# A change to a kernel

A Trainium2 kernel in Tile. Each change is traced through the code before it is run; then its result is given, and at the end why.

## The inputs

From the reference program:

~~~python
kernel_name = 'mk_gnn_ffn_d2_gnn_r8_2711c7'
~~~

The reference program's inputs, by name, type and shape:

~~~text
x: float32 [12500, 256]
src: int32 [212500]
dst: int32 [212500]
L0_gnn_W: float32 [256, 256]
L0_gnn_att_src: float32 [4, 64]
L0_gnn_att_dst: float32 [4, 64]
L0_gnn_bias: float32 [256]
L0_ffn_Wr: float32 [256, 8]
L0_ffn_br: float32 [8]
L0_ffn_W1: float32 [8, 256, 256]
L0_ffn_b1: float32 [8, 256]
L0_ffn_g1: float32 [8, 256]
L0_ffn_be1: float32 [8, 256]
L0_ffn_m1: float32 [8, 256]
L0_ffn_v1: float32 [8, 256]
L0_ffn_W2: float32 [8, 256, 256]
L0_ffn_b2: float32 [8, 256]
L0_ffn_g2: float32 [8, 256]
L0_ffn_be2: float32 [8, 256]
L0_ffn_m2: float32 [8, 256]
L0_ffn_v2: float32 [8, 256]
L0_ffn_Wo: float32 [8, 256, 256]
L0_ffn_bo: float32 [8, 256]
L1_gnn_W: float32 [256, 256]
L1_gnn_att_src: float32 [8, 32]
L1_gnn_att_dst: float32 [8, 32]
L1_gnn_bias: float32 [256]
L1_gnn_gamma: float32 [256]
L1_gnn_beta: float32 [256]
L1_ffn_W_gat: float32 [256, 16]
L1_ffn_att_src: float32 [4, 4]
L1_ffn_att_dst: float32 [4, 4]
L1_ffn_b_gat: float32 [16]
L1_ffn_ln_gamma: float32 [16]
L1_ffn_ln_beta: float32 [16]
L1_ffn_W1: float32 [4, 256, 512]
L1_ffn_b1: float32 [4, 512]
L1_ffn_W2: float32 [4, 512, 256]
L1_ffn_b2: float32 [4, 256]
L1_ffn_edge_index: int32 [2, 131072]
~~~

## The kernel

This version passes the check below. Parts that the changes do not touch are left out, as marked.

~~~python
from contextlib import ExitStack
import concourse.bass as bass
import concourse.tile as tile
from concourse import mybir
from concourse.bass import ds
F32 = mybir.dt.float32
F32R = mybir.dt.float32r
BF16 = mybir.dt.bfloat16
I32 = mybir.dt.int32
AF = mybir.ActivationFunctionType
ALU = mybir.AluOpType
AX = mybir.AxisListType
PSUM = bass.MemoryType.PSUM
DRAM = bass.MemoryType.DRAM
N = 12500
D = 256
P = 128
NT = 125
NTILE = N // NT
NPAIR = NTILE // 2
E0 = 212500
R0, C0 = 125, 1700
EG = 131072
RG, CG = 128, 1024
T0 = 18
TG = 17
NTG = 66
NTH = 104
FP = 64
BP = 2560
# ... lines 31 to 33 left out
def window(ap, dims):
    return bass.AP(ap.tensor, ap.offset, dims, runtime_checks=ap.runtime_checks)
class Graph:
    def __init__(self, H, W, T, E, blk, nblk):
        self.H, self.W, self.T, self.E = H, W, T, E
        self.C = W // H
        self.ROW = W + 2 * H
        self.blk, self.nblk = blk, nblk
        self.eps_den = None
# ... lines 43 to 45 left out
def _build(ctx, tc, nc, d, out, stop, force_slow):
    v, s, pe, gp, sy = nc.vector, nc.scalar, nc.tensor, nc.gpsimd, nc.sync
    s.preload_act_table_set("natural_log_exp_and_others")
    cp = ctx.enter_context(tc.tile_pool(name="const", bufs=1))
    dr = ctx.enter_context(tc.tile_pool(name="dram", bufs=1, space=DRAM))
    g0 = Graph(4, D, T0, E0, SB0, E0 // SB0)
    g1 = Graph(8, D, T0, E0, SB0, E0 // SB0)
    g2 = Graph(4, 16, TG, EG, SBG, EG // SBG)
    g0.tab = dr.tile([N, g0.ROW], F32, name="tab0")
    g1.tab = dr.tile([N, g1.ROW], F32, name="tab1")
    g2.tab = dr.tile([N, g2.ROW], F32, name="tab2")
    g0.srcp = g1.srcp = dr.tile([E0 + BP], I32, name="srcp0")
    g0.dlp = g1.dlp = dr.tile([FP + E0 + BP], BF16, name="dlp0")
    g2.srcp = dr.tile([EG + BP], I32, name="srcp2")
    g2.dlp = dr.tile([FP + EG + BP], BF16, name="dlp2")
# ... lines 61 to 63 left out
    g2.dsti = dst2
    x2d = dr.tile([N, D], F32, name="x2d")
    x3d = dr.tile([N, D], F32, name="x3d")
# ... lines 67 to 69 left out
    ident = cp.tile([P, P], F32, name="ident")
    anti = cp.tile([P, P], F32, name="anti")
    identb = cp.tile([P, P], BF16, name="identb")
# ... lines 73 to 75 left out
    gp.iota(iorow_i, pattern=[[1, P]], base=0, channel_multiplier=0)
    gp.iota(iocol_i, pattern=[[1, 1]], base=0, channel_multiplier=1)
# ... lines 78 to 101 left out
    def attw(pool, g, name, w, asrc, adst):
        H, W = g.H, g.W
        wc = pool.tile([P, 2, g.ROW], F32, name=f"wc{name}")
        sy.dma_start(wc[:, :, 0:W], w.rearrange("(k p) c -> p k c", p=P))
        with tc.tile_pool(name=f"attw{name}", bufs=1) as tp:
# ... lines 107 to 109 left out
            for k in range(2):
                for q in range(2):
                    pr = tp.tile([P, W], F32, name=f"pr{k}{q}")
# ... lines 113 to 117 left out
    def pads(g, pp):
        pi = pp.tile([P, BP // P], I32, name="pi")
        pb = pp.tile([P, FP], BF16, name="pb")
# ... lines 121 to 135 left out
    def row_starts(g, pp, pps, df, rows, cols, nt, name):
# ... lines 137 to 140 left out
        pr = pps.tile([P, 512], F32, name="mm")
# ... lines 142 to 156 left out
        pr2 = pps.tile([P, 512], F32, name="mm")
# ... lines 158 to 166 left out
        mx = pp.tile([1, 2], F32, name="mx")
# ... lines 168 to 175 left out
    with tc.tile_pool(name="pre0", bufs=1) as pp, tc.tile_pool(name="pre0p", bufs=1, space=PSUM) as pps:
# ... lines 177 to 203 left out
    g2.rpi = cp.tile([1, NTH], I32, name="rpi2")
    def sort_steps(pp, pps):
# ... lines 206 to 223 left out
        cur = [ka, kb]
# ... lines 225 to 236 left out
                pt = pps.tile([P, 512], F32, name="mm")
# ... lines 238 to 286 left out
    def rstd_of(sp, var, eps, name):
        sh = list(var.shape)
        vp = sp.tile(sh, F32, name=f"vp{name}")
        v.tensor_scalar(vp, var, eps, None, ALU.add)
        y = sp.tile(sh, F32, name=f"ry{name}")
        s.activation(y, vp, AF.Ln)
        s.activation(y, y, AF.Exp, scale=-0.5)
        t = sp.tile(sh, F32, name=f"rt{name}")
        if sh[1] == 1:
            v.scalar_tensor_tensor(t, y, vp, y, ALU.mult, ALU.mult)
        else:
            v.tensor_tensor(t, y, vp, ALU.mult)
            v.tensor_tensor(t, t, y, ALU.mult)
        v.tensor_scalar(t, t, -0.5, 1.5, ALU.mult, ALU.add)
        v.tensor_tensor(y, y, t, ALU.mult)
        return y
    def layernorm(sp, xt, name):
        n = xt.shape[0]
        st = sp.tile([n, 6], F32, name=f"bst{name}")
        v.bn_stats(st, xt)
        mv = sp.tile([n, 2], F32, name=f"bmv{name}")
        v.bn_aggr(mv, st)
        y = rstd_of(sp, mv[:, 1:2], 1e-5, name)
        xn = sp.tile([n, D], F32, name=f"xn{name}")
        v.tensor_scalar(xn, xt, mv[:, 0:1], y, ALU.subtract, ALU.mult)
        return xn
    def turned(pm, xn):
        pt = pm.tile([P, 2, NT], F32, name="mm")
        for k in range(2):
            pe.transpose(pt[:, k, :], xn[:, k * P : (k + 1) * P], ident[:NT, :NT])
        return pt
    def table(sp, pm, g, wc, xT, i):
        pt = pm.tile([P, 512], F32, name="mm")
        for k in range(2):
            pe.matmul(pt[:NT, : g.ROW], xT[:, k, :], wc[:, k, :], start=(k == 0), stop=(k == 1))
        row = sp.tile([NT, g.ROW], F32, name="row", bufs=1)
        s.copy(row, pt[:NT, : g.ROW])
        sy.dma_start(g.tab[ds(i * NT, NT), :], row)
    def load_own(sp, g, i, bufs=None, name="own"):
        own = sp.tile([NT, g.ROW], F32, name=name, bufs=bufs)
# ... lines 327 to 339 stand in the diff
            self.Q = [k.tile([P, 2, H, T], F32, name=f"Q{q}") for q in range(2)]
            self.z = [k.tile([P, 3 * H], F32, name=f"z{q}") for q in range(2)]
            self.fz = [k.tile([P, 3 * H], BF16, name=f"fz{q}") for q in range(2)]
            self.S = [k.tile([2 * H, P + 1], F32, name=f"S{q}") for q in range(2)]
            for q in range(2):
                v.memset(self.Q[q], NEG)
                v.memset(self.z[q], 0.0)
                v.memset(self.fz[q], 0.0)
                v.memset(self.S[q], NEG)
# ... lines 349 to 355 stand in the diff
            if self.next == len(self.chunks):
                return
            i, q = self.chunks[self.next]
            self.next += 1
            if q == 0:
                self.m[i] = self.pre(i)
            m, g = self.m[i], self.g
            H, T, W = g.H, g.T, g.W
            t0, n = self.cols[q]
            R = self.r.tile([P, self.ch, g.ROW], F32, name="R")
            for t in range(n):
                gp.indirect_dma_start(
                    out=R[:, t, :], out_offset=None, in_=g.tab[:, :],
                    in_offset=bass.IndirectOffsetOnAxis(ap=m["idx"][:, t0 + t : t0 + t + 1], axis=0))
            asc = m["asc"]
            s.copy(asc[:, 0, :, t0 : t0 + n], R[:, 0:n, W : W + H].rearrange("p t h -> p h t"))
# ... lines 372 to 377 stand in the diff
            par = i % 2
            m = dict(i=i, R=[])
            idx = w.tile([P, T + 1], I32, name="idx", bufs=3)
            v.tensor_copy(idx[0:1, T : T + 1], g.rpi[0:1, i : i + 1])
            st = sy.value_load(idx[0:1, T : T + 1], min_val=0, max_val=g.E)
            sy.dma_start(idx[:, 0:T], g.srcp[ds(st, P * T)].rearrange("(p t) -> p t", t=T))
            dlw = w.tile([P, T + 2], BF16, name="dlw")
# ... lines 385 to 391 stand in the diff
            v.tensor_copy(prs[:, 0, :], a)
            v.tensor_tensor(r1, a, prs[:, 0, :], ALU.subtract)
            v.tensor_copy(prs[:, 1, :], r1)
            v.tensor_tensor(prs[:, 2, :], r1, prs[:, 1, :], ALU.subtract)
            oht = drow.rearrange("p (e t) -> p e t", t=T)
            v.tensor_scalar(oht, oht, iocol[:NT, par : par + 1], None, ALU.is_equal)
            aos = w.tile([P, 2, H, T], F32, name="aos")
            if self.wide:
                ao = self.pm.tile([P, 512], F32, name="mm")
                ao = ao[:, : T * 6 * H].rearrange("p (t q a) -> p t q a", t=T, q=3)
                for t in range(T):
                    pe.matmul(ao[:, t], oht[:, :, t], prs, start=True, stop=True)
                av = [ao[:, :, q, :].rearrange("p t (a h) -> p a h t", a=2) for q in range(3)]
                s.copy(aos, av[0])
                for q in (1, 2):
                    for a2 in range(2):
                        v.tensor_tensor(aos[:, a2], aos[:, a2], av[q][:, a2], ALU.add)
            else:
                ao = self.pm.tile([P, 512], F32, name="mm")
                ao = ao[:, : T * 2 * H].rearrange("p (t a) -> p t a", t=T)
                for t in range(T):
                    for q in range(3):
                        pe.matmul(ao[:, t, :], oht[:, :, t], prs[:, q, :], start=(q == 0), stop=(q == 2))
                s.copy(aos, ao.rearrange("p t (a h) -> p a h t", a=2))
            nb = w.tile([P, T + 1], F32, name="nb")
            v.tensor_tensor(nb, dlw[:, 1 : T + 2], dlw[:, 0 : T + 1], ALU.not_equal)
            v.tensor_scalar(nb, nb, NEG, None, ALU.mult)
            nbm = w.tile([P, T], F32, name="nbm")
            v.tensor_scalar(nbm, nb[:, 0:T], -1.0, NEG, ALU.mult, ALU.add)
            Q, fz = self.Q[par], self.fz[par]
            v.tensor_copy(Q[:, 0, :, 1:T], nb[:, 1:T].unsqueeze(1).to_broadcast([P, H, T - 1]))
            v.tensor_copy(Q[:, 1, :, 1:T], nb[:, T - 1 : 0 : -1].unsqueeze(1).to_broadcast([P, H, T - 1]))
            fm = w.tile([P, 2, T], F32, name="fm")
            v.tensor_tensor_scan(fm[:, 0, :], nb[:, 0:T], zeros[:, :T], 0.0, ALU.add, ALU.min)
            v.tensor_tensor_scan(fm[:, 1, :], nb[:, T:0:-1], zeros[:, :T], 0.0, ALU.add, ALU.min)
            ib = w.tile([P, 1], F32, name="ib")
            v.tensor_reduce(ib, nb[:, 1:T], AX.X, ALU.min)
            v.tensor_tensor(
                fz.rearrange("p (a h) -> p a h", h=H)[:, 0:3:2, :],
                nb[:, 0 : T + 1 : T].unsqueeze(2).to_broadcast([P, 2, H]),
                ib.unsqueeze(2).to_broadcast([P, 2, H]), ALU.add)
            pc = self.pc.tile([P, 2 * P + 2 * H], F32, name="pc")
            pe.matmul(pc[: 2 * H, 0:P], fz[:, 0 : 2 * H], identb, start=True, stop=False)
            pe.matmul(pc[: 2 * H, 0:P], fz[:, H : 3 * H], antib, start=False, stop=True)
            fs = w.tile([2 * H, P], BF16, name="fs")
            s.copy(fs, pc[: 2 * H, 0:P])
            es = w.tile([P, H, T], F32, name="es")
            v.tensor_tensor(es, aos[:, 0], aos[:, 1], ALU.add)
# ... lines 440 to 446 stand in the diff
            H, T, W, ROW = g.H, g.T, g.W, g.ROW
            par = m["i"] % 2
            Q, z, S = self.Q[par], self.z[par], self.S[par]
            aos, fm, fs, pc, es, asc = (m[k] for k in ("aos", "fm", "fs", "pc", "es", "asc"))
            v.tensor_copy(asc[:, 1], asc[:, 0, :, ::-1])
            sc = w.tile([P, 2, H, T], F32, name="sc")
            v.tensor_tensor_scan(
                sc.rearrange("p a h t -> p (a h t)"), Q.rearrange("p a h t -> p (a h t)"),
                asc.rearrange("p a h t -> p (a h t)"), NEG, ALU.add, ALU.max)
            v.tensor_copy(z.rearrange("p (a h) -> p a h", h=H)[:, 0:3:2, :], sc[:, :, :, T - 1])
            pe.matmul(pc[: 2 * H, P : 2 * P], z[:, 0 : 2 * H], ident, start=True, stop=False)
            pe.matmul(pc[: 2 * H, P : 2 * P], z[:, H : 3 * H], anti, start=False, stop=True)
            v.tensor_tensor_scan(S[:, 1 : P + 1], fs, pc[: 2 * H, P : 2 * P], NEG, ALU.add, ALU.max)
            srv = w.tile([2 * H, P], F32, name="srv")
            s.copy(srv, S[:, P - 1 :: -1])
# ... lines 462 to 468 stand in the diff
            v.tensor_tensor(sc, sc, e2, ALU.max)
            seg = w.tile([P, H, T], F32, name="seg")
            v.tensor_tensor(seg, sc[:, 0], sc[:, 1, :, ::-1], ALU.max)
            v.tensor_tensor(seg, seg, aos[:, 0], ALU.max)
            v.tensor_tensor(seg, seg, aos[:, 1], ALU.add)
            v.scalar_tensor_tensor(seg, seg, 0.2, seg, ALU.mult, ALU.max)
            v.tensor_tensor(e2[:, 0], asc[:, 0], aos[:, 1], ALU.add)
# ... lines 476 to 499 stand in the diff
                for t in range(n):
                    pe.matmul(U[:NT], oh[:, t, :], R[:, t, :], start=(t0 + t == 0), stop=(t0 + t == T - 1))
                self.gather()
                yield
            return U[:NT], m["own"]
    class SlowPools:
        def __init__(self, c):
            self.w = c.enter_context(tc.tile_pool(name="sw", bufs=1))
            self.p = c.enter_context(tc.tile_pool(name="sp", bufs=1, space=PSUM))
            k = c.enter_context(tc.tile_pool(name="sk", bufs=1))
            self.base = k.tile([P, 1], F32, name="base")
    def slow_ranges(g, c, name):
        k = c.enter_context(tc.tile_pool(name="srk", bufs=1))
        rng = k.tile([1, 2 * NTH], I32, name=f"rng{name}")
        nb, blk = g.nblk, g.blk
        rows = R0 if g is not g2 else RG
        per = nb // rows
        with tc.tile_pool(name="sr", bufs=1) as pp, tc.tile_pool(name="srp", bufs=1, space=PSUM) as pps:
            di = pp.tile([rows, per, blk], I32, name="di")
# ... lines 519 to 521 left out
            for q, op in enumerate((ALU.max, ALU.min)):
                bm = pp.tile([rows, per], F32, name=f"bm{q}")
                v.tensor_reduce(bm, df, AX.X, op)
                sy.dma_start(bmm[q, 0:nb].rearrange("(p a) -> p a", a=per), bm)
            b1 = pp.tile([NTH, nb], F32, name="b1")
            b2 = pp.tile([NTH, nb], F32, name="b2")
# ... lines 528 to 544 left out
            for q in range(2):
                pr = pps.tile([1, NTH], F32, name="pr")
# ... lines 547 to 549 left out
    def agg_slow(sl, g, i, rng, own):
        H, W, ROW, C, B = g.H, g.W, g.ROW, g.C, g.blk
# ... lines 552 to 556 left out
        acc = w.tile([NT, ROW], F32, name="acc")
        v.memset(acc, 0.0)
        def block(e):
# ... lines 560 to 563 left out
            R = w.tile([B, ROW], F32, name="sR")
# ... lines 565 to 570 left out
            oh = w.tile([B, NT], F32, name="soh")
            v.tensor_scalar(oh, iorow[:B, :NT], rel, None, ALU.is_equal)
            return R, oh
        with tc.For_i(lo, hi, 1) as e:
            R, oh = block(e)
            ohm = w.tile([B, NT], F32, name="ohm")
            v.tensor_scalar(ohm, oh, -NEG, NEG, ALU.mult, ALU.add)
            for h in range(H):
                X = w.tile([B, NT], F32, name="X")
# ... lines 580 to 582 left out
                mx = w.tile([NT, 1], F32, name="smx")
# ... lines 584 to 591 left out
        es = w.tile([NT, H], F32, name="es")
# ... lines 593 to 595 left out
        s.activation(acc[:, W + H : ROW], es, AF.Exp)
        with tc.For_i(lo, hi, 1) as e:
            R, oh = block(e)
            pt = sl.p.tile([NT, B], F32, name="px")
            pe.transpose(pt, oh, ident[:B, :B])
            ohT = w.tile([NT, B], F32, name="ohT")
            v.tensor_copy(ohT, pt)
            pa = sl.p.tile([B, 2 * H], F32, name="pa")
            pe.matmul(pa, ohT, adm, start=True, stop=True)
            ee = w.tile([B, H], F32, name="ee")
            v.tensor_tensor(ee, R[:, W : W + H], pa[:, 0:H], ALU.add)
            v.scalar_tensor_tensor(ee, ee, 0.2, ee, ALU.mult, ALU.max)
            v.tensor_tensor(ee, ee, pa[:, H : 2 * H], ALU.subtract)
            v.tensor_scalar(ee, ee, 0.0, None, ALU.min)
            s.activation(R[:, W : W + H], ee, AF.Exp)
            Rh = R[:, 0:W].rearrange("p (h c) -> p h c", h=H)
            v.tensor_tensor(Rh, Rh, R[:, W : W + H].unsqueeze(2).to_broadcast([B, H, C]), ALU.mult)
            pu = sl.p.tile([NT, W + H], F32, name="spu")
            pe.matmul(pu, oh, R[:, 0 : W + H], start=True, stop=True)
            v.tensor_tensor(acc[:, 0 : W + H], acc[:, 0 : W + H], pu, ALU.add)
        return acc
    def normalised(sp, g, U, own, y=None):
        H, W, ROW, C = g.H, g.W, g.ROW, g.C
        dw = sp.tile([NT, 2 * H], F32, name="dw")
        s.copy(dw, U[:, W:ROW])
        ws = sp.tile([NT, H], F32, name="ws")
# ... lines 622 to 629 stand in the diff
        yv = y.rearrange("p (h c) -> p h c", h=H)
        v.tensor_tensor(yv, own[:, 0:W].rearrange("p (h c) -> p h c", h=H), ws.unsqueeze(2).to_broadcast([NT, H, C]), ALU.mult)
        v.tensor_tensor(y, y, U[:, 0:W], ALU.add)
        v.tensor_tensor(yv, yv, tot.unsqueeze(2).to_broadcast([NT, H, C]), ALU.mult)
        return y
    def split(eng, hi, lo, x):
        s.copy(hi, x)
        eng.tensor_tensor(lo, x, hi, ALU.subtract)
    def mm3(ps, wh, wl, xh, xl, first, last):
        pe.matmul(ps, wh, xh, start=first, stop=False)
        pe.matmul(ps, wh, xl, start=False, stop=False)
        pe.matmul(ps, wl, xh, start=False, stop=last)
    E8 = 8
    wA = ctx.enter_context(ExitStack())
    wp = wA.enter_context(tc.tile_pool(name="wp", bufs=1))
    WF = []
    for n in ("W1", "W2", "Wo"):
        WF.append((wp.tile([P, E8, 2, D], F32R, name=f"{n}h"), wp.tile([P, E8, 2, D], F32R, name=f"{n}l")))
    Wrh = wp.tile([P, 2, E8], F32R, name="Wrh")
    Wrl = wp.tile([P, 2, E8], F32R, name="Wrl")
    bo = wp.tile([E8, D], F32, name="bo")
    sy.dma_start(bo, d["L0_ffn_bo"])
    bias0 = bcast(wp, "bias0", d["L0_gnn_bias"], D)
# ... lines 653 to 655 left out
    with ExitStack() as c0:
        k0 = c0.enter_context(tc.tile_pool(name="k0", bufs=1))
        sp = c0.enter_context(tc.tile_pool(name="p0", bufs=2))
        pm = c0.enter_context(tc.tile_pool(name="p0p", bufs=2, space=PSUM))
        pw = c0.enter_context(tc.tile_pool(name="p0w", bufs=1, space=PSUM))
        wc0 = attw(k0, g0, "0", d["L0_gnn_W"], d["L0_gnn_att_src"], d["L0_gnn_att_dst"])
        def ffn0_weights():
            wr = k0.tile([P, 2, E8], F32, name="wr")
            sy.dma_start(wr, d["L0_ffn_Wr"].rearrange("(k p) e -> p k e", p=P))
            split(v, Wrh, Wrl, wr)
            for l in "12":
# ... lines 667 to 679 left out
                sb = wp.tile([P, 16], F32, name=f"shift{l}")
# ... lines 681 to 683 left out
            for l, n in enumerate(("W1", "W2", "Wo")):
                wf = k0.tile([P, E8, 2, D], F32, name="wf")
                sy.dma_start(wf, d[f"L0_ffn_{n}"].rearrange("e (k p) c -> p e k c", p=P))
                if l < 2:
                    sb = k0.tile([P, E8, D], F32, name="sbb")
# ... lines 689 to 695 left out
        GR = 4
        work = ffn0_weights()
        for q in range(NTILE // GR):
            x4 = sp.tile([NT, GR, D], F32, name="x4")
            sy.dma_start(x4, d["x"][ds(q * GR * NT, GR * NT), :].rearrange("(a p) c -> p a c", p=NT))
            st = sp.tile([NT, GR, 6], F32, name="st4")
            mv = sp.tile([NT, GR, 2], F32, name="mv4")
# ... lines 703 to 717 left out
                    pt = pm.tile([P, 512], F32, name="pr")
# ... lines 719 to 726 left out
        for _ in work:
            pass
    def softmax8(sp, lg):
        mx = sp.tile([NT, 1], F32, name="gmx")
        v.tensor_reduce(mx, lg, AX.X, ALU.max)
        v.tensor_scalar(mx, mx, -1.0, None, ALU.mult)
        ex = sp.tile([NT, E8], F32, name="gex", bufs=4)
        sm = sp.tile([NT, 1], F32, name="gsm")
        s.activation(ex, lg, AF.Exp, bias=mx, accum_out=sm)
# ... lines 736 to 738 left out
    def phase1_edges(sp, pm, pr, agg):
        xh = sp.tile([P, 2, 2 * NT], F32R, name="xh")
        xl = sp.tile([P, 2, 2 * NT], F32R, name="xl")
        x1, gw = [], []
        for k in range(2):
            i = pr * 2 + k
            kk = slice(k * NT, (k + 1) * NT)
            xt = sp.tile([NT, D], F32, name="xt")
            sy.dma_start(xt, d["x"][ds(i * NT, NT), :])
            U, own = yield from agg(i)
# ... lines 749 to 756 left out
            pg = pm.tile([P, 512], F32, name="mm")
# ... lines 758 to 763 left out
            pw = pm.tile([P, 512], F32, name="mm")
            pe.transpose(pw[:E8, :NT], w, ident[:NT, :NT])
            wT = sp.tile([E8, NT], F32, name="wT")
            s.copy(wT, pw[:E8, :NT])
            pb = pm.tile([P, 512], F32, name="mm")
# ... lines 769 to 772 left out
    def phase1_experts(sp, pm, xh, xl, x1, gw):
        def hidden(e, l, hh, hl):
            wh, wl = WF[l]
            ps = pm.tile([P, 2, 2 * NT], F32, name="mm")
            hf = sp.tile([P, 2, 2 * NT], F32, name="hf")
            for j in range(2):
                jj = slice(j * P, (j + 1) * P)
                for c in range(2):
                    mm3(ps[:, j], wh[:, e, c, jj], wl[:, e, c, jj], hh[:, c, :], hl[:, c, :], c == 0, c == 1)
                s.activation(hf[:, j], ps[:, j], AF.Relu, bias=shifts[l][:, 2 * e + j : 2 * e + j + 1])
            nh = sp.tile([P, 2, 2 * NT], F32R, name="hh", bufs=4)
            nl = sp.tile([P, 2, 2 * NT], F32R, name="hl", bufs=4)
            split(v, nh, nl, hf)
            return nh, nl
        def outer(e, hh, hl):
            wh, wl = WF[2]
            for k in range(2):
                kk = slice(k * NT, (k + 1) * NT)
                po = pm.tile([P, 512], F32, name="mm")
                for c in range(2):
                    mm3(po[:NT, :D], hh[:, c, kk], hl[:, c, kk], wh[:, e, c, :], wl[:, e, c, :], c == 0, c == 1)
                v.scalar_tensor_tensor(x1[k], po[:NT, :D], gw[k][:, e : e + 1], x1[k], ALU.mult, ALU.add)
        h1, h2 = {}, {}
        for e in range(E8 + 2):
            if e < E8:
                h1[e] = hidden(e, 0, xh, xl)
            if 1 <= e <= E8:
                h2[e - 1] = hidden(e - 1, 1, *h1.pop(e - 1))
            if e >= 2:
                outer(e - 2, *h2.pop(e - 2))
            yield
    def phase1_rows(sp, pm, pr, x1):
        for k in range(2):
            i = pr * 2 + k
            sy.dma_start(x2d[ds(i * NT, NT), :], x1[k])
            xn = layernorm(sp, x1[k], "a")
            xTk = sp.tile([P, 2, NT], F32, name="xTk", bufs=1)
            s.copy(xTk, turned(pm, xn))
            yield
            table(sp, pm, g1, wc1, xTk, i)
            yield
    def done(gen):
        while True:
            try:
                next(gen)
            except StopIteration as e:
# ... lines 819 to 827 stand in the diff
            u = agg_slow(sl, g, i, rng, own)
            v.tensor_scalar(sl.base, sl.base, float(NT), None, ALU.add)
            return u, own
            yield
        return f
    fl0 = nc.values_load(flag0[0:1, 0:1], min_val=0, max_val=1)
    with tc.If(fl0 > 0) as cmp:
        with ExitStack() as c:
            sp = c.enter_context(tc.tile_pool(name="s1", bufs=2))
            pm = c.enter_context(tc.tile_pool(name="pm1", bufs=2, space=PSUM))
            pf = c.enter_context(tc.tile_pool(name="pf1", bufs=3, space=PSUM))
            ed = Edges(c, pm, g0, NTILE, 3, 10, True, 1)
            state = {}
            none = iter(())
            for pr in range(NPAIR + 2):
                ed_ = phase1_edges(sp, pm, pr, ed.sums) if pr < NPAIR else none
                ex = phase1_experts(sp, pf, *state[pr - 1]) if 1 <= pr <= NPAIR else none
                ro = phase1_rows(sp, pm, pr - 2, state.pop(pr - 2)[2]) if pr >= 2 else none
                state[pr] = woven((ed_, 18, 0.0, 0.9), (ex, 10, 0.0, 1.0), (ro, 4, 0.0, 0.4))[0]
    with cmp.Else():
        with ExitStack() as c:
            rng = slow_ranges(g0, c, "0")
            sl = SlowPools(c)
            sp = c.enter_context(tc.tile_pool(name="s1", bufs=2))
            pm = c.enter_context(tc.tile_pool(name="pm1", bufs=3, space=PSUM))
            v.memset(sl.base, 0.0)
            with tc.For_i(0, NPAIR, 1) as pr:
                st = done(phase1_edges(sp, pm, pr, stepped(sl, g0, rng)))
# ... lines 856 to 858 left out
    def dump(xd):
        with tc.tile_pool(name="dbg", bufs=2) as sp:
# ... lines 861 to 866 left out
    E4 = 4
    w1 = ctx.enter_context(tc.tile_pool(name="w1", bufs=1))
    V1 = [w1.tile([P, E4, 2, 512], F32R, name=f"V1{q}") for q in "hl"]
    V2 = [w1.tile([P, E4, 4, D], F32R, name=f"V2{q}") for q in "hl"]
    b2 = w1.tile([E4, D], F32, name="b2")
    b1 = w1.tile([P, 16], F32, name="b1")
    lt = w1.tile([NT, E4, E4], F32, name="lt")
    bgat = bcast(w1, "bgat", d["L1_ffn_b_gat"], 16)
    lng = bcast(w1, "lng", d["L1_ffn_ln_gamma"], 16)
    lnb = bcast(w1, "lnb", d["L1_ffn_ln_beta"], 16)
# ... lines 877 to 880 left out
        pt = pps.tile([P, 512], F32, name="mm")
# ... lines 882 to 900 left out
    def phase2_tile(sp, pm, k, i, half, pair, agg):
        xt = sp.tile([NT, D], F32, name="xt")
        sy.dma_start(xt, x2d[ds(i * NT, NT), :])
        U, own = done(agg(i))
        y = normalised(sp, g1, U, own)
        v.tensor_tensor(y, y, k["bias"], ALU.add)
# ... lines 907 to 919 left out
    with tc.If(fl0 > 0) as cmp:
        with ExitStack() as c:
# ... lines 922 to 924 left out
            pm = c.enter_context(tc.tile_pool(name="pm2", bufs=4, space=PSUM))
            ed = Edges(c, pm, g1, NTILE, 3, 14, False)
            sorting = sort_steps(pp, pm)
            weights = ffn1_weights(pp, pm)
            for i in range(NTILE):
                phase2_tile(sp, pm, kk, i, i % 2, i // 2, ed.sums)
                for _ in range(2):
                    next(sorting, None)
                if i % 6 == 3:
                    next(weights, None)
            for _ in sorting:
                pass
            for _ in weights:
                pass
    with cmp.Else():
        with ExitStack() as c:
            with tc.tile_pool(name="t2", bufs=1) as pp, tc.tile_pool(name="pm2", bufs=3, space=PSUM) as pm:
                for _ in sort_steps(pp, pm):
                    pass
                for _ in ffn1_weights(pp, pm):
                    pass
            rng = slow_ranges(g1, c, "1")
            sl = SlowPools(c)
            kk = phase2_constants(c.enter_context(tc.tile_pool(name="k2", bufs=1)))
            sp = c.enter_context(tc.tile_pool(name="s2", bufs=2))
            pm = c.enter_context(tc.tile_pool(name="pm2", bufs=3, space=PSUM))
            v.memset(sl.base, 0.0)
            with tc.For_i(0, NPAIR, 1) as pr:
                for h in range(2):
                    phase2_tile(sp, pm, kk, pr * 2 + h, h, pr, stepped(sl, g1, rng))
# ... lines 955 to 1031 stand in the diff
                    for c in range(2):
                        mm3(ps[:, j2], V1[0][:, e, c, jj], V1[1][:, e, c, jj], xh[:, c, :], xl[:, c, :], c == 0, c == 1)
# ... lines 1034 to 1067 stand in the diff
            sl = SlowPools(c)
            sp = c.enter_context(tc.tile_pool(name="s3", bufs=2))
# ... lines 1070 to 1076 stand in the diff
    "L0_ffn_g2", "L0_ffn_be2", "L0_ffn_m2", "L0_ffn_v2", "L0_ffn_Wo", "L0_ffn_bo", "L1_gnn_W", "L1_gnn_att_src",
    "L1_gnn_att_dst", "L1_gnn_bias", "L1_gnn_gamma", "L1_gnn_beta", "L1_ffn_W_gat", "L1_ffn_att_src",
    "L1_ffn_att_dst", "L1_ffn_b_gat", "L1_ffn_ln_gamma", "L1_ffn_ln_beta", "L1_ffn_W1", "L1_ffn_b1", "L1_ffn_W2",
    "L1_ffn_b2", "L1_ffn_edge_index",
]
def kernel(**inputs):
    import numpy as np
    import concourse.bacc as bacc
    from concourse.bass_utils import run_bass_kernel_spmd
    nc = bacc.Bacc("TRN2", target_bir_lowering=False, num_devices=1)
    arrays, d = {}, {}
    for name in _INS:
        a = np.ascontiguousarray(inputs[name])
        arrays[f"in_{name}"] = a
        d[name] = nc.dram_tensor(f"in_{name}", a.shape, mybir.dt.from_np(a.dtype), kind="ExternalInput").ap()
    out = nc.dram_tensor("out", (N, D), F32, kind="ExternalOutput").ap()
# ... lines 1093 to 1096 left out
~~~

## The check

Each version is built for the chip and then run in the instruction-level simulator with its race detector on. The run must end, and the outputs must be finite and agree with the reference within bounds. A version can fail by a data race, a semaphore race, a deadlock, NaN or inf, wrong values, a read of memory that it has not written, or a refusal by the build. The simulator fills memory that was never written with NaN and refuses most reads of bytes that still belong to an earlier tile. Tile gives a tile its slot at its first write; tiles of one tag take their slots in the order in which the code first writes them, while other ready work may be reordered; a deadlock over slots is found when the kernel is built.

## Change 1, to the kernel above

~~~diff
--- before.py
+++ after.py
@@ -327,13 +327,13 @@
         sy.dma_start(own, g.tab[ds(i * NT, NT), :])
         return own
     class Edges:
-        def __init__(self, c, pm, g, nt, ch, ring, wide, pu=2):
+        def __init__(self, c, pm, g, nt, ch, ring, wide, pu=2, group=0, tail=0):
             self.g, self.nt, self.ch, self.wide = g, nt, ch, wide
             self.w = c.enter_context(tc.tile_pool(name="fw", bufs=2))
             self.r = c.enter_context(tc.tile_pool(name="fr", bufs=ring))
-            self.pm = pm
+            self.pm, self.group, self.tail = pm, group, tail
             self.pc = c.enter_context(tc.tile_pool(name="fpc", bufs=1, space=PSUM))
-            self.pu = c.enter_context(tc.tile_pool(name="fpu", bufs=pu, space=PSUM))
+            self.pu = c.enter_context(tc.tile_pool(name="fpu", bufs=pu, space=PSUM)) if pu else None
             self.ph = c.enter_context(tc.tile_pool(name="fph", bufs=1, space=PSUM))
             k = c.enter_context(tc.tile_pool(name="fk", bufs=1))
             H, T = g.H, g.T
@@ -349,7 +349,7 @@
             self.cols = [(t, min(ch, T - t)) for t in range(0, T, ch)]
             self.chunks = [(i, q) for i in range(nt) for q in range(len(self.cols))]
             self.next = 0
-            self.m = {}
+            self.m, self.X, self.og_of = {}, {}, {}
             for _ in range(ring):
                 self.gather()
         def gather(self):
@@ -372,6 +372,17 @@
             m["R"].append(R)
             if t0 + n == T:
                 self.chain(m)
+        def own(self, i):
+            if not self.group:
+                return load_own(self.w, self.g, i, 3)
+            q, j = divmod(i, self.group)
+            if j == 0:
+                n = min(self.group, self.nt - i)
+                self.og = self.og_of[q] = self.w.tile([NT, self.group, self.g.ROW], F32, name="own", bufs=5)
+                sy.dma_start(
+                    self.og[:, 0:n],
+                    self.g.tab[ds(i * NT, n * NT), :].rearrange("(a p) c -> p a c", p=NT))
+            return self.og[:, j]
         def pre(self, i):
             g, w = self.g, self.w
             H, T, W, ROW = g.H, g.T, g.W, g.ROW
@@ -385,7 +396,7 @@
             sy.dma_start(dlw, window(g.dlp[ds(st + (FP - 1), P * T + 2)], [[T, P], [1, T + 2]]))
             drow = w.tile([NT, P * T], BF16, name="drow")
             sy.dma_start(drow, g.dlp[ds(st + FP, P * T)].partition_broadcast(NT))
-            own = load_own(w, g, i, 3)
+            own = m["own"] = self.own(i)
             a = own[:, W:ROW]
             prs = w.tile([NT, 3, 2 * H], BF16, name="prs")
             r1 = w.tile([NT, 2 * H], F32, name="r1")
@@ -440,7 +451,7 @@
             v.scalar_tensor_tensor(es, es, 0.2, es, ALU.mult, ALU.max)
             v.tensor_tensor(es, es, nbm.unsqueeze(1).to_broadcast([P, H, T]), ALU.add)
             asc = w.tile([P, 2, H, T], F32, name="asc")
-            m.update(idx=idx, own=own, oht=oht, aos=aos, fm=fm, fs=fs, pc=pc, es=es, asc=asc)
+            m.update(idx=idx, oht=oht, aos=aos, fm=fm, fs=fs, pc=pc, es=es, asc=asc)
             return m
         def chain(self, m):
             g, w = self.g, self.w
@@ -462,7 +473,13 @@
             pc2 = pc[:, 2 * P :]
             pe.matmul(pc2[:, 0:H], S[:, 0:P], ident[: 2 * H, 0:H], start=True, stop=True)
             pe.matmul(pc2[:, H : 2 * H], srv, ident[: 2 * H, H : 2 * H], start=True, stop=True)
-            e2 = w.tile([P, 2, H, T], F32, name="e2")
+            if self.group:
+                q, j = divmod(m["i"], self.group)
+                if j == 0:
+                    self.X[q] = self.window(q)
+                e2 = self.X[q][1][:, j]
+            else:
+                e2 = w.tile([P, 2, H, T], F32, name="e2")
             v.tensor_tensor(
                 e2, fm.unsqueeze(2).to_broadcast([P, 2, H, T]),
                 pc2.rearrange("p (a h) -> p a h", a=2).unsqueeze(3).to_broadcast([P, 2, H, T]), ALU.add)
@@ -476,24 +493,40 @@
             v.scalar_tensor_tensor(e2[:, 0], e2[:, 0], 0.2, e2[:, 0], ALU.mult, ALU.max)
             v.tensor_tensor(e2[:, 0], e2[:, 0], seg, ALU.subtract)
             v.tensor_tensor(e2[:, 1], es, seg, ALU.subtract)
+            if self.group:
+                return
             e2v = e2.rearrange("p a h t -> p (a h) t")
             for (t0, n), R in zip(self.cols, m["R"]):
                 s.activation(R[:, 0:n, W:ROW].rearrange("p t a -> p a t"), e2v[:, :, t0 : t0 + n], AF.Exp)
-        def sums(self, i):
-            if i >= self.nt:
-                return None, load_own(self.w, self.g, i, 2, "own_alone")
+        def window(self, q):
+            H, T = self.g.H, self.g.T
+            n = self.group * 2 * H * T
+            x = self.w.tile([P, n + self.tail], F32, name="X", bufs=5)
+            gp.memset(x[:, n:], 0.0)
+            if (q + 1) * self.group > self.nt:
+                v.memset(x[:, 0:n], 0.0)
+            return x, x[:, 0:n].rearrange("p (j a h t) -> p j a h t", j=self.group, a=2, h=H), x[:NT, n:]
+        def sums(self, i, U=None):
             g, w, m = self.g, self.w, self.m.pop(i)
-            H, T, W, C = g.H, g.T, g.W, g.C
+            H, T, W, ROW, C = g.H, g.T, g.W, g.ROW, g.C
             ohs = []
             for t0, n in self.cols:
-                po = self.ph.tile([P, 8, P], BF16, name="po")
-                for t in range(n):
-                    pe.transpose(po[:, t, :NT], m["oht"][:, :, t0 + t], identb[:NT, :NT])
                 oh = w.tile([P, self.ch, NT], F32, name="oh", bufs=4)
-                s.copy(oh[:, 0:n, :], po[:, 0:n, :NT])
+                for b in range(0, n, 8):
+                    nb = min(8, n - b)
+                    po = self.ph.tile([P, 8, P], BF16, name="po")
+                    for t in range(nb):
+                        pe.transpose(po[:, t, :NT], m["oht"][:, :, t0 + b + t], identb[:NT, :NT])
+                    s.copy(oh[:, b : b + nb, :], po[:, 0:nb, :NT])
                 ohs.append(oh)
+            if self.group:
+                q, j = divmod(i, self.group)
+                X = self.X[q][1][:, j].rearrange("p a h t -> p t (a h)")
+                for (t0, n), R in zip(self.cols, m["R"]):
+                    gp.tensor_copy(R[:, 0:n, W:ROW], X[:, t0 : t0 + n])
             yield
-            U = self.pu.tile([P, g.ROW], F32, name="U")
+            if U is None:
+                U = self.pu.tile([P, g.ROW], F32, name="U")
             for (t0, n), R, oh in zip(self.cols, m["R"], ohs):
                 Rh = R[:, 0:n, 0:W].rearrange("p t (h c) -> p t h c", h=H)
                 v.tensor_tensor(Rh, Rh, R[:, 0:n, W : W + H].unsqueeze(3).to_broadcast([P, n, H, C]), ALU.mult)
@@ -622,8 +655,6 @@
         v.scalar_tensor_tensor(ws, dw[:, 0:H], 0.0, dw[:, H : 2 * H], ALU.is_equal, ALU.add)
         tot = sp.tile([NT, H], F32, name="tot")
         v.tensor_tensor(tot, dw[:, 0:H], ws, ALU.add)
-        if g.eps_den:
-            v.tensor_scalar(tot, tot, g.eps_den, None, ALU.add)
         v.reciprocal(tot, tot)
         if y is None:
             y = sp.tile([NT, W], F32, name=f"y{W}", bufs=1)
@@ -819,9 +850,20 @@
                 return e.value
     def woven(*gens):
         todo = sorted((lo + (hi - lo) * (q + 1) / n, j) for j, (g, n, lo, hi) in enumerate(gens) for q in range(n))
+        ends = [None] * len(gens)
+        def step(j):
+            try:
+                next(gens[j][0])
+                return True
+            except StopIteration as e:
+                ends[j] = ends[j] or e.value
+                return False
         for _, j in todo:
-            next(gens[j][0], None)
-        return [done(g[0]) for g in gens]
+            step(j)
+        for j in range(len(gens)):
+            while step(j):
+                pass
+        return ends
     def stepped(sl, g, rng):
         def f(i):
             own = load_own(sl.w, g, i)
@@ -955,77 +997,96 @@
     if stop == "p2":
         return dump(x3d)
     g2.eps_den = 1e-16
-    def gates(sp, g, U, own):
-        if U is None:
-            y = sp.tile([NT, 16], F32, name="y16", bufs=1)
-            v.tensor_scalar(y, own[:, 0:16], 1.0 / (1.0 + g.eps_den), None, ALU.mult)
-        else:
-            y = normalised(sp, g, U, own)
-        v.tensor_tensor(y, y, bgat, ALU.add)
-        st = sp.tile([NT, 6], F32, name="gst")
-        v.bn_stats(st, y)
-        mv = sp.tile([NT, 2], F32, name="gmv")
-        v.bn_aggr(mv, st)
-        r = rstd_of(sp, mv[:, 1:2], 1e-5, "g")
-        v.tensor_scalar(y, y, mv[:, 0:1], r, ALU.subtract, ALU.mult)
-        v.tensor_tensor(y, y, lng, ALU.mult)
-        v.tensor_tensor(y, y, lnb, ALU.add)
-        sco = sp.tile([NT, E4], F32, name="sco")
-        v.tensor_reduce(sco, y.rearrange("p (h e) -> p e h", h=4), AX.X, ALU.add)
+    def rsqrt(sp, x, name):
+        sh = list(x.shape)
+        b = sp.tile(sh, I32, name=f"qb{name}")
+        v.tensor_scalar(b, x.bitcast(I32), 1, None, ALU.logical_shift_right)
+        f = sp.tile(sh, F32, name=f"qf{name}")
+        v.tensor_scalar(f, b, -1.0, float(0x5F3759DF), ALU.mult, ALU.add)
+        v.tensor_copy(b, f)
+        y = b.bitcast(F32)
+        for q in range(4):
+            t = sp.tile(sh, F32, name=f"qt{name}")
+            v.tensor_tensor(t, y, x, ALU.mult)
+            v.tensor_tensor(t, t, y, ALU.mult)
+            v.tensor_scalar(t, t, -0.5, 1.5, ALU.mult, ALU.add)
+            z = sp.tile(sh, F32, name=f"qy{name}", bufs=2)
+            v.tensor_tensor(z, y, t, ALU.mult)
+            y = z
+        return y
+    def wide(t, n, m=16):
+        return t.unsqueeze(1).to_broadcast([NT, n, m])
+    def gate_scores(sp, y, n, name):
+        v.tensor_tensor(y, y, wide(bgat, n), ALU.add)
+        mu = sp.tile([NT, n], F32, name=f"mu{name}")
+        v.tensor_reduce(mu, y, AX.X, ALU.add)
+        v.tensor_scalar(mu, mu, 1.0 / 16, None, ALU.mult)
+        v.tensor_tensor(y, y, mu.unsqueeze(2).to_broadcast([NT, n, 16]), ALU.subtract)
+        sq = sp.tile([NT, n, 16], F32, name=f"sq{name}")
+        v.tensor_tensor(sq, y, y, ALU.mult)
+        var = sp.tile([NT, n], F32, name=f"var{name}")
+        v.tensor_reduce(var, sq, AX.X, ALU.add)
+        v.tensor_scalar(var, var, 1.0 / 16, 1e-5, ALU.mult, ALU.add)
+        r = rsqrt(sp, var, name)
+        v.tensor_tensor(y, y, r.unsqueeze(2).to_broadcast([NT, n, 16]), ALU.mult)
+        v.tensor_tensor(y, y, wide(lng, n), ALU.mult)
+        v.tensor_tensor(y, y, wide(lnb, n), ALU.add)
+        sco = sp.tile([NT, n, E4], F32, name=f"sco{name}")
+        v.tensor_reduce(sco, y.rearrange("p n (h e) -> p n e h", h=4), AX.X, ALU.add)
         v.tensor_scalar(sco, sco, 0.25, None, ALU.mult)
-        sa = sco.unsqueeze(2).to_broadcast([NT, E4, E4])
-        sb = sco.unsqueeze(1).to_broadcast([NT, E4, E4])
-        gt = sp.tile([NT, E4, E4], F32, name="gt")
-        eq = sp.tile([NT, E4, E4], F32, name="eq")
+        mx = sp.tile([NT, n], F32, name=f"gmx{name}")
+        v.tensor_reduce(mx, sco, AX.X, ALU.max)
+        return sco, mx.unsqueeze(2).to_broadcast([NT, n, E4])
+    def gate_weights(sp, sco, ex, w, name):
+        n = sco.shape[1]
+        gt = sp.tile([NT, n, E4, E4], F32, name=f"gt{name}")
+        eq = sp.tile([NT, n, E4, E4], F32, name=f"eq{name}")
+        sa = sco.unsqueeze(3).to_broadcast([NT, n, E4, E4])
+        sb = sco.unsqueeze(2).to_broadcast([NT, n, E4, E4])
         v.tensor_tensor(gt, sb, sa, ALU.is_gt)
         v.tensor_tensor(eq, sb, sa, ALU.is_equal)
-        v.tensor_tensor(eq, eq, lt, ALU.mult)
+        v.tensor_tensor(eq, eq, lt.unsqueeze(1).to_broadcast([NT, n, E4, E4]), ALU.mult)
         v.tensor_tensor(gt, gt, eq, ALU.add)
-        rk = sp.tile([NT, E4], F32, name="rk")
+        rk = sp.tile([NT, n, E4], F32, name=f"rk{name}")
         v.tensor_reduce(rk, gt, AX.X, ALU.add)
-        mx = sp.tile([NT, 1], F32, name="gmx")
-        v.tensor_reduce(mx, sco, AX.X, ALU.max)
-        v.tensor_scalar(mx, mx, -1.0, None, ALU.mult)
-        ex = sp.tile([NT, E4], F32, name="gex4")
-        s.activation(ex, sco, AF.Exp, bias=mx)
-        v.scalar_tensor_tensor(ex, rk, 1.5, ex, ALU.is_lt, ALU.mult)
-        sm = sp.tile([NT, 1], F32, name="gsm")
-        v.tensor_reduce(sm, ex, AX.X, ALU.add)
+        v.scalar_tensor_tensor(w, rk, 1.5, ex, ALU.is_lt, ALU.mult)
+        sm = sp.tile([NT, n], F32, name=f"gsm{name}")
+        v.tensor_reduce(sm, w, AX.X, ALU.add)
         v.reciprocal(sm, sm)
-        v.tensor_scalar(ex, ex, sm, None, ALU.mult)
-        return ex
-    def phase3_gates(sp, pm, pr, agg):
-        acc, gw = [], []
-        for k in range(2):
-            i = pr * 2 + k
-            xt = sp.tile([NT, D], F32, name="xt", bufs=6)
-            sy.dma_start(xt, x3d[ds(i * NT, NT), :])
-            U, own = done(agg(i))
-            w = gates(sp, g2, U, own)
-            wk = sp.tile([NT, E4], F32, name="wk", bufs=6)
-            v.tensor_copy(wk, w)
-            gw.append(wk)
-            pw = pm.tile([P, 512], F32, name="mm")
-            pe.transpose(pw[:E4, :NT], w, ident[:NT, :NT])
-            wT = sp.tile([E4, NT], F32, name="wT")
-            s.copy(wT, pw[:E4, :NT])
-            pb = pm.tile([P, 512], F32, name="mm")
-            pe.matmul(pb[:NT, :D], wT, b2, start=True, stop=True)
-            v.tensor_tensor(xt, xt, pb[:NT, :D], ALU.add)
-            acc.append(xt)
-        return acc, gw
-    def phase3_nodes(sp, pm, pr, acc, gw):
+        v.tensor_tensor(w, w, sm.unsqueeze(2).to_broadcast([NT, n, E4]), ALU.mult)
+    def attended(sp, g, U, own, n, name):
+        H, W, ROW, C = g.H, g.W, g.ROW, g.C
+        dw = sp.tile([NT, n, 2 * H], F32, name=f"dw{name}")
+        s.copy(dw, U[:, :, W:ROW])
+        ws = sp.tile([NT, n, H], F32, name=f"ws{name}")
+        v.scalar_tensor_tensor(ws, dw[:, :, 0:H], 0.0, dw[:, :, H : 2 * H], ALU.is_equal, ALU.add)
+        tot = sp.tile([NT, n, H], F32, name=f"tot{name}")
+        v.tensor_tensor(tot, dw[:, :, 0:H], ws, ALU.add)
+        v.tensor_scalar(tot, tot, g.eps_den, None, ALU.add)
+        v.reciprocal(tot, tot)
+        y = sp.tile([NT, n, W], F32, name=f"y{name}")
+        yv = y.rearrange("p n (h c) -> p n h c", h=H)
+        v.tensor_tensor(
+            yv, own[:, :, 0:W].rearrange("p n (h c) -> p n h c", h=H),
+            ws.unsqueeze(3).to_broadcast([NT, n, H, C]), ALU.mult)
+        v.tensor_tensor(y, y, U[:, :, 0:W], ALU.add)
+        v.tensor_tensor(yv, yv, tot.unsqueeze(3).to_broadcast([NT, n, H, C]), ALU.mult)
+        return y
+    def phase3_experts(sp, pf, pr, gw):
         xT = sp.tile([P, 2, 2 * NT], F32, name="xTp")
         sy.dma_start(xT, xt3d[ds(pr, 1)].rearrange("o p (c f) -> (o p) c f", c=2))
+        acc = sp.tile([NT, 2, D], F32, name="acc")
+        sy.dma_start(acc, x3d[ds(pr * 2 * NT, 2 * NT), :].rearrange("(a p) c -> p a c", p=NT))
         xh = sp.tile([P, 2, 2 * NT], F32R, name="xh")
         xl = sp.tile([P, 2, 2 * NT], F32R, name="xl")
         split(v, xh, xl, xT)
-        for e in range(E4):
+        yield
+        def hidden(e):
             hf = sp.tile([P, 4, 2 * NT], F32, name="hf")
             hh = sp.tile([P, 4, 2 * NT], F32R, name="hh")
             hl = sp.tile([P, 4, 2 * NT], F32R, name="hl")
             for jp in range(2):
-                ps = pm.tile([P, 2, 2 * NT], F32, name="mm")
+                ps = pf.tile([P, 2, 2 * NT], F32, name="mm")
                 for j2 in range(2):
                     j = jp * 2 + j2
                     jj = slice(j * P, (j + 1) * P)
@@ -1034,34 +1095,91 @@
                     s.activation(hf[:, j], ps[:, j2], AF.Gelu, bias=b1[:, 4 * e + j : 4 * e + j + 1])
                 jq = slice(2 * jp, 2 * jp + 2)
                 split(v, hh[:, jq], hl[:, jq], hf[:, jq])
+            return hh, hl
+        def outer(e, hh, hl):
             for k in range(2):
                 kk = slice(k * NT, (k + 1) * NT)
-                po = pm.tile([P, 512], F32, name="mm")
+                po = pf.tile([P, 512], F32, name="mm")
                 for c in range(4):
                     mm3(po[:NT, :D], hh[:, c, kk], hl[:, c, kk], V2[0][:, e, c, :], V2[1][:, e, c, :], c == 0, c == 3)
-                v.scalar_tensor_tensor(acc[k], po[:NT, :D], gw[k][:, e : e + 1], acc[k], ALU.mult, ALU.add)
+                v.scalar_tensor_tensor(acc[:, k], po[:NT, :D], gw[:, k, e : e + 1], acc[:, k], ALU.mult, ALU.add)
+        h = {}
+        for e in range(E4 + 1):
+            if e < E4:
+                h[e] = hidden(e)
+                yield
+            if e > 0:
+                outer(e - 1, *h.pop(e - 1))
+                yield
         for k in range(2):
-            sy.dma_start(out[ds((pr * 2 + k) * NT, NT), :], acc[k])
+            pw = pf.tile([P, 512], F32, name="mm")
+            pe.transpose(pw[:E4, :NT], gw[:, k], ident[:NT, :NT])
+            wT = sp.tile([E4, NT], F32, name="wT")
+            s.copy(wT, pw[:E4, :NT])
+            pb = pf.tile([P, 512], F32, name="mm")
+            pe.matmul(pb[:NT, :D], wT, b2, start=True, stop=True)
+            v.tensor_tensor(acc[:, k], acc[:, k], pb[:NT, :D], ALU.add)
+        sy.dma_start(out[ds(pr * 2 * NT, 2 * NT), :].rearrange("(a p) c -> p a c", p=NT), acc)
+    GQ = 4
+    def phase3_edges(sp, ed, pu, q):
+        n = min(GQ, NTG - q * GQ)
+        U = pu.tile([P, GQ, g2.ROW], F32, name="U")
+        for j in range(n):
+            yield from ed.sums(q * GQ + j, U[:, j])
+        y = attended(sp, g2, U[:NT, 0:n], ed.og_of.pop(q)[:, 0:n], n, f"e{n}")
+        return gate_scores(sp, y, n, f"e{n}")
     flb = cp.tile([1, 1], I32, name="flagb")
     v.tensor_tensor(flb, flag0, flag2, ALU.mult)
     fl2 = nc.values_load(flb[0:1, 0:1], min_val=0, max_val=1)
     with tc.If(fl2 > 0) as cmp:
         with ExitStack() as c:
             sp = c.enter_context(tc.tile_pool(name="s3", bufs=2))
-            pm = c.enter_context(tc.tile_pool(name="pm3", bufs=4, space=PSUM))
-            ed = Edges(c, pm, g2, NTG, 6, 9, True)
-            order, rest = [], list(range(NTG // 2, NPAIR))
-            for pr in range(NTG // 2):
-                order.append(pr)
-                if pr % 2 == 1 and rest:
-                    order.append(rest.pop(0))
-            order += rest
-            prev = None
-            for pr in order + [None]:
-                cur = (pr, *phase3_gates(sp, pm, pr, ed.sums)) if pr is not None else None
-                if prev is not None:
-                    phase3_nodes(sp, pm, *prev)
-                prev = cur
+            pf = c.enter_context(tc.tile_pool(name="pf3", bufs=4, space=PSUM))
+            pm = c.enter_context(tc.tile_pool(name="pm3", bufs=1, space=PSUM))
+            pu = c.enter_context(tc.tile_pool(name="pu3", bufs=1, space=PSUM))
+            nr = NTILE - NTG
+            wr = c.enter_context(tc.tile_pool(name="k3", bufs=1)).tile([NT, nr, E4], F32, name="wr")
+            with tc.tile_pool(name="r3", bufs=1) as rp:
+                o = rp.tile([NT, nr, g2.ROW], F32, name="own_rest")
+                sy.dma_start(o, g2.tab[ds(NTG * NT, nr * NT), :].rearrange("(a p) c -> p a c", p=NT))
+                y = rp.tile([NT, nr, 16], F32, name="y_rest")
+                v.tensor_scalar(y, o[:, :, 0:16], 1.0 / (1.0 + g2.eps_den), None, ALU.mult)
+                sco, mx = gate_scores(rp, y, nr, "r")
+                ex = rp.tile([NT, nr, E4], F32, name="ex_rest")
+                v.tensor_tensor(ex, sco, mx, ALU.subtract)
+                s.activation(ex, ex, AF.Exp)
+                gate_weights(rp, sco, ex, wr, "r")
+            ed = Edges(c, pm, g2, NTG, TG, 10, True, 0, GQ, GQ * E4)
+            rest = [(pr, wr[:, 2 * pr - NTG : 2 * pr - NTG + 2]) for pr in range(NTG // 2, NPAIR)]
+            nq = -(-NTG // GQ)
+            for pr, w in rest[:3]:
+                done(phase3_experts(sp, pf, pr, w))
+            rest = rest[3:]
+            scores = None
+            for q in range(nq + 1):
+                x, _, tail = ed.X[q] if q < nq else ed.window(q)
+                pairs = []
+                if scores is not None:
+                    sco, mx = scores
+                    n = sco.shape[1]
+                    tv = tail[:, 0 : n * E4].rearrange("p (n e) -> p n e", e=E4)
+                    v.tensor_tensor(tv, sco, mx, ALU.subtract)
+                s.activation(x, x, AF.Exp)
+                if scores is not None:
+                    w = sp.tile([NT, GQ, E4], F32, name="wk", bufs=3)
+                    gate_weights(sp, sco, tv, w[:, 0:n], f"e{n}")
+                    pairs = [((q - 1) * GQ // 2 + k, w[:, 2 * k : 2 * k + 2]) for k in range(n // 2)]
+                for _ in range(2 if q == 0 else 1 if q < 6 or q > 10 else 0):
+                    if rest:
+                        pairs.append(rest.pop(0))
+                gens = [(phase3_experts(sp, pf, pr, w), 9, k / len(pairs), (k + 1) / len(pairs)) for k, (pr, w) in enumerate(pairs)]
+                scores = None
+                if q < nq:
+                    scores = woven((phase3_edges(sp, ed, pu, q), 9, 0.0, 1.0), *gens)[0]
+                else:
+                    pairs = [done(g[0]) for g in gens]
+            for pr, w in rest:
+                done(phase3_experts(sp, pf, pr, w))
     with cmp.Else():
         with ExitStack() as c:
             rng = slow_ranges(g2, c, "2")
@@ -1070,7 +1188,16 @@
             pm = c.enter_context(tc.tile_pool(name="pm3", bufs=3, space=PSUM))
             v.memset(sl.base, 0.0)
             with tc.For_i(0, NPAIR, 1) as pr:
-                phase3_nodes(sp, pm, pr, *phase3_gates(sp, pm, pr, stepped(sl, g2, rng)))
+                gw = sp.tile([NT, 2, E4], F32, name="gw")
+                for k in range(2):
+                    u, own = done(stepped(sl, g2, rng)(pr * 2 + k))
+                    y = attended(sp, g2, u.unsqueeze(1), own.unsqueeze(1), 1, "s")
+                    sco, mx = gate_scores(sp, y, 1, "s")
+                    ex = sp.tile([NT, 1, E4], F32, name="exs")
+                    v.tensor_tensor(ex, sco, mx, ALU.subtract)
+                    s.activation(ex, ex, AF.Exp)
+                    gate_weights(sp, sco, ex, gw[:, k : k + 1], "s")
+                done(phase3_experts(sp, pm, pr, gw))
 _INS = [
     "x", "src", "dst", "L0_gnn_W", "L0_gnn_att_src", "L0_gnn_att_dst", "L0_gnn_bias", "L0_ffn_Wr", "L0_ffn_br",
     "L0_ffn_W1", "L0_ffn_b1", "L0_ffn_g1", "L0_ffn_be1", "L0_ffn_m1", "L0_ffn_v1", "L0_ffn_W2", "L0_ffn_b2",
~~~

### Trace

1. Hunks in order.
- `Edges.__init__`: gains `group`, `tail`; `fpu` exists only if `pu` is nonzero; dictionaries `X`, `og_of`.
- `own`, `pre`: grouped load into tag `own`, `[NT, 4, 24]`, `bufs=5`.
- `chain`: in group mode `e2` is a slice of window `X`, and the Exp is skipped.
- `window`: tag `X`, `bufs=5`, two memsets.
- `sums`: `po` in batches of 8, GpSimd copy from `X` into `R`, external `U`.
- `normalised`: `eps_den` line removed.
- `woven`: keeps return values, drains generators after `todo`.
- Phase 3 helpers: `rsqrt`, `gate_scores`, `gate_weights`, `attended`.
- `phase3_experts`: now a generator; new tag `acc` in `s3` (`bufs=2`); tag `mm` in `pf3`; bias moved to the end, before the store.
- Fast driver: pools `pf3` 4, `pm3` 1, `pu3` 1; `Edges(..., TG, 10, True, 0, GQ, GQ * E4)`.
- Slow driver: uses the new helpers.

2. PSUM count, fast branch: `pf3` 4 + `pm3` 1 + `pu3` 1 + `fpc` 1 + `fph` 1 = 8 banks of 8. `ao` uses 17·6·4 = 408 columns, `pc` 264, `U` 4·24 = 96, `po` 8·128·2 = 2048 bytes. Each fits one bank.

3. Do four groups in the one `U` bank damage each other? The Trainium skill, "PSUM — Partial Sum Buffer", states that a first matmul clears the written-bits of the bank and leaves the data. `ed.sums(q * GQ + j, U[:, j])` issues all 17 matmuls of tile j before tile j+1 starts, and each writes its own 24 columns. Finished sums survive. `attended` reads `U[:NT, 0:n]` only, with n = 2 at q = 16.

4. Is `X[q]` complete before `s.activation(x, x, AF.Exp)`? `cols = [(0, 17)]`, so each `gather` finishes one tile. The constructor chains tiles 0 to 9, and each `sums` adds one. At trip q tiles up to 4q+9 are chained, while `X[q]` needs 4q+3.
Both halves of `e2` are written on 128 partitions, and `gp.memset(x[:, n:], 0.0)` covers the tail. For q = 16, (16+1)·4 = 68 > 66 triggers `v.memset(x[:, 0:n], 0.0)`; q = 17 does likewise. No unwritten byte is read. At most `X[q]` to `X[q+3]` are live against five slots, and `own` follows the same count.

5. Does `drow` (2 slots) survive a lead of ten tiles? `drow` of tile i is released by the transposes in `sums(i)`. The Exp on `X[0]` needs `drow` 3, hence the transposes of tile 1, hence `oh` 0 and 1 of four slots. These transposes do not depend on the Exp, so they can move ahead.
For q = 1, `drow` 7 needs `oh` 5, which needs `oh` 1 released by the matmuls of group 0. Those precede the second Exp. For q = 16, `drow` 65 needs `oh` 63, inside group 15. This chain has no cycle.

6. Operands. The GpSimd memset and copy touch `X` and `R`, both SBUF. `v.tensor_tensor(y, y, U[:, :, 0:W], ALU.add)` has one PSUM input. In `rsqrt`, `qy` iteration 2 takes the slot of iteration 0, whose readers all sit in iteration 1. How the builder treats the integer shift with immediate `1` is not in the printed lines.
`eps_den` is set only on `g2`, which now goes through `attended`, where it is added. For `ch = 3` the new `po` loop runs once per column block, as `range(0, 3, 8)` gives.

7. Yield count of `phase3_experts`: one after `split`, four after `hidden`, four after `outer`, nine in all. `gens` gives `n = 9`, so `todo` makes nine `next` calls and stops at the ninth yield. The tail (`pw`, `pb`, the add, `sy.dma_start(out[...], acc)`) needs a tenth call. That call comes only in `while step(j)`, after all of `todo`.
`phase3_edges` has 4·2 = 8 yields and returns on its ninth step.

8. Pairs per trip. `rest` holds pairs 33 to 49, 17 entries. Three are run through `done`, and each stores its `acc` at once. At q = 0 `scores` is None and two rest pairs are popped: two `acc` tiles in two slots, both stored in the drain.
At q = 1, n = 4 gives pairs 0 and 1, and `1 if q < 6` adds pair 38. Call them A, B and C, with ranges 0 to 1/3, 1/3 to 2/3 and 2/3 to 1. The code order is nine steps of A, nine of B, nine of C, then the tails of A, B and C.

9. Can C get a slot for `acc`? `acc = sp.tile([NT, 2, D], F32, name="acc")` has no `bufs`, so it has two slots, held by A and B. A slot frees after that pair's store, which follows `v.tensor_tensor(acc[:, k], acc[:, k], pb[:NT, :D], ALU.add)`. That add needs `pw` and `pb`, both tag `mm` in `pf3`. The code writes them after all sixteen `mm` tiles of C, and tiles of one tag are first written in code order.

10. Can those sixteen tiles pass without `acc`? The four slots of `pf3`, by hand for C:
- `hidden(0)` and `hidden(1)`: four `ps` tiles, each released by its Gelu.
- `outer(0)`: two `po` tiles. The only reader is `v.scalar_tensor_tensor(acc[:, k], po[:NT, :D], ..., acc[:, k], ...)`, which waits for the load of C's `acc`. Two slots stay held.
- `hidden(2)`: two `ps` tiles use the other two slots. `hh` and `hl` reuse the slots of e = 0, released by the matmuls of `outer(0)`.
- `outer(1)`: two more `po` tiles, held for the same reason. All four slots are taken.
- `hidden(3)`: `ps` finds no slot, and A's `pw` stands behind it in tag order.
The cycle: C's `acc` waits for the store of A, the store waits for `pw` and `pb`, these wait for an `mm` slot, and every `mm` slot waits for C's `acc`. B's tail is later still, so it frees nothing. Reordering of ready work cannot break this.

11. Remaining places. At q = 17 the generators run through `done` one after another, tail included. The slow branch runs one pair per trip with three `mm` slots; each `po` is consumed by an `acc` already loaded. An SBUF total cannot be formed, since the lines that may close `wp` are left out.

12. Weighing. The `acc` and `mm` cycle at q = 1 follows from printed lines and holds on every schedule. It is a deadlock over slots, so it should be found when the kernel is built, before any simulated read or value. A refusal for space or for an operand in `rsqrt` could come earlier, but no printed line shows one. The forecast is a deadlock.

Verdict before the run: it deadlocks (chance of passing: 6 in 100).

### Result

The version deadlocked.

~~~text
DeadlockException: Deadlock detected!
Tile acc_95994 (needed by I-95995, InstDMACopy from kernel.py::1079) is waiting for a slot of tag 'acc' (without tag= or offset=, a tile's tag is its name) of pool 's3' (bufs=2); all of that tag's slots are held by acc_94889, acc_95371.
Tile xh_97054 (needed by I-97056, InstTensorCopy from kernel.py::667) is waiting for a slot of tag 'xh' (without tag= or offset=, a tile's tag is its name) of pool 's3' (bufs=2); all of that tag's slots are held by xh_95996, xh_96572.
Tile xTp_98249 (needed by I-98250, InstDMACopy from kernel.py::1077) is waiting for a slot of tag 'xTp' (without tag= or offset=, a tile's tag is its name) of pool 's3' (bufs=2); all of that tag's slots are held by xTp_97050, xTp_97673.
Tile mm_96358 (needed by I-96359, InstMatmult from kernel.py::670) is waiting for a slot of tag 'mm' (without tag= or offset=, a tile's tag is its name) of pool 'pf3' (bufs=4); all of that tag's slots are held by mm_96099, mm_96113, mm_96327, mm_96341.
Tile X_104161 (needed by I-104162, InstMemset from kernel.py::505) is waiting for a slot of tag 'X' (without tag= or offset=, a tile's tag is its name) of pool 'fw' (bufs=5); all of that tag's slots are held by X_100994, X_102675, X_95951, X_97632, X_99313.
Tile wk_99916 (needed by I-99925, InstTensorScalarPtr from kernel.py::1052) is waiting for a slot of tag 'wk' (without tag= or offset=, a tile's tag is its name) of pool 's3' (bufs=3); all of that tag's slots are held by wk_94873, wk_96554, wk_98235.
Tile rke4_103285 (needed by I-103286, InstTensorReduce from kernel.py::1051) is waiting for a slot of tag 'rke4' (without tag= or offset=, a tile's tag is its name) of pool 's3' (bufs=2); all of that tag's slots are held by rke4_101604, rke4_99923.
[cut]
~~~

## Trying a fix

Steps 7 to 10 found it: `acc_95994` is C's, `acc_94889` and `acc_95371` belong to A and B, and four `mm` tiles fill `pf3`. The message is cut. Each tail must run inside its own range; a tenth step supplies that without a third `acc` slot.

~~~diff
--- before.py
+++ after.py
@@ -1173,5 +1173,5 @@
                     if rest:
                         pairs.append(rest.pop(0))
-                gens = [(phase3_experts(sp, pf, pr, w), 9, k / len(pairs), (k + 1) / len(pairs)) for k, (pr, w) in enumerate(pairs)]
+                gens = [(phase3_experts(sp, pf, pr, w), 10, k / len(pairs), (k + 1) / len(pairs)) for k, (pr, w) in enumerate(pairs)]
                 scores = None
                 if q < nq:
~~~

The tenth `next` runs the bias and store, so A's tail precedes B's first step and B's precedes C's. Every `acc` and `mm` slot then waits only on earlier code. Space is unchanged. The edge tiles in the message had already advanced several trips, which speaks against a second cycle there. Values, the integer shift in `rsqrt` and an unformed SBUF total remain the risks, so a pass is likely, not certain. Chance of passing: 82 in 100.

The patched version passed the check.

The run confirms that with `10` the build finds an order and that the simulated outputs pass the check; the patched version was not run on a chip. The patch cures the fault: each tail now stands before the next pair's first step, while edges and pairs remain woven. It gives up only the postponing of tails to the drain. The tails did not have to run inside their ranges: no trip has more than three pairs, so on the printed lines a third slot for `acc` would also break this cycle. That was not run, and its room in SBUF cannot be counted from the printed lines.

## Why change 1 failed

Tile's rule decides: tiles of one tag are first written in code order, and a slot returns only after its last access. A store written late can still be scheduled early if it is ready. A's store could not be: its `pw` and `pb` take `mm` slots after C's tiles in code order, and C's `po` tiles hold all four of those slots until C's `acc` has a slot and is loaded.

Before the change, `phase3_nodes` ran one pair through to its store before the next pair's expert steps began. Its accumulators were the `xt` tiles, with `bufs=6`, enough for the two pairs then open.

On a chip. The build stops while the instructions are being ordered, so no program exists and nothing reaches a chip.

The trace in hindsight. The verdict before the run was right, and steps 7 to 10 decided it. Step 6 left the integer shift in `rsqrt` open, and step 11 left the SBUF total open on left-out lines. The patched version keeps both unchanged and passed, so neither is refused in the build or the simulator. The eight yields that step 7 gives to `phase3_edges` hold for trips 0 to 15; trip 16 has two tiles and four yields, and `woven` keeps the value it returned early. The run of the patched version showed no second fault behind the deadlock.

To carry over. When generators are interleaved by a fixed step count, check that the count covers the code after the last yield. Then compare the tiles still held across interleaved generators with the `bufs` of their tags, in code order of first writes. Where the slots are too few, ask whether the code that releases a held tile itself needs a slot that comes, in tag order, behind the work that waits.
